# Four-layer graph network forward pass with similarity edges and graph attention

A Trainium2 kernel in Tile, and a series of changes to it. Each change is traced through the code, then its result is given.

The kernel runs four graph layers over nodes cut into tiles of 128: `late`, `range(15)` and `sets` fit T = 22 tiles in NG = 6 groups, the last tile having TAIL rows, fewer than 128. In the degree sums and `aggregate`, rows of `adjT` arrive through pinned DMAs on the sync queue into the four rotating slots of tag `big`, or into `res` tiles that stay for reuse. The tensor engine accumulates six column blocks in the PSUM banks `acc0` to `acc5`, and the vector and scalar engines copy them out and apply normalisation and activations. The attention layer sorts nodes by score through `order_d`, builds a `table` of partial sums at the sorted knots and interpolates between two gathered rows. Waits are derived from tile accesses; a tile takes its slot at its first write and frees it after its last access, and `pin` keeps chosen instructions in program order.

## The inputs

The reference program's inputs, by name, type and shape:

~~~text
x: float32 [2708, 128]
adj: float32 [2708, 2708]
L0_gnn_W1: float32 [128, 128]
L0_gnn_b1: float32 [128]
L0_gnn_W2: float32 [128, 128]
L0_gnn_b2: float32 [128]
L1_gnn_W: float32 [128, 128]
L1_gnn_a: float32 [1, 256]
L2_gnn_W_self: float32 [128, 128]
L2_gnn_W_neigh: float32 [128, 128]
L3_gnn_kernel: float32 [128, 128]
L3_gnn_bias: float32 [128]
~~~

## The kernel

This version passes the check below.

~~~python
from contextlib import ExitStack
import concourse.bass as bass
import concourse.tile as tile
from concourse.ap import dram_disjoint_views
from concourse import mybir
from concourse.masks import make_identity
from concourse._compat import with_exitstack
F32 = mybir.dt.float32
U32 = mybir.dt.uint32
BF16 = mybir.dt.bfloat16
AF = mybir.ActivationFunctionType
ALU = mybir.AluOpType
AX = mybir.AxisListType
PSUM = bass.MemoryType.PSUM
DRAM = bass.MemoryType.DRAM
P = 128
TOPK = 4
PER = P - 2
BIG = float(2**23)
@with_exitstack
def kernel_body(
    ctx: ExitStack,
    tc: tile.TileContext,
    x: bass.AP,
    adjT: bass.AP,
    l0_w1: bass.AP,
    l0_b1: bass.AP,
    l0_w2: bass.AP,
    l0_b2: bass.AP,
    l1_w: bass.AP,
    l1_a: bass.AP,
    l2_ws: bass.AP,
    l2_wn: bass.AP,
    l3_k: bass.AP,
    l3_b: bass.AP,
    out: bass.AP,
):
    nc = tc.nc
    N, D = x.shape
    assert D == P
    T = -(-N // P)
    TAIL = N - (T - 1) * P
    KBS = [(k0, min(512, N - k0)) for k0 in range(0, N, 512)]
    NKB = len(KBS)
    GROUPS = [(t, min(t + 4, T)) for t in range(0, T, 4)]
    L0_RES = 5
    TAIL_RES = 6
    def width(t):
        return TAIL if t == T - 1 else P
    def cols(t):
        return slice(t * P, t * P + width(t))
    consts = ctx.enter_context(tc.tile_pool(name="consts", bufs=1))
    keep = ctx.enter_context(tc.tile_pool(name="keep", bufs=1))
    small = ctx.enter_context(tc.tile_pool(name="small", bufs=2))
    lay = ctx.enter_context(tc.tile_pool(name="lay", bufs=1))
    big = ctx.enter_context(tc.tile_pool(name="big", bufs=4))
    dram = ctx.enter_context(tc.tile_pool(name="dram", bufs=1, space=DRAM))
    ps_s = ctx.enter_context(tc.tile_pool(name="ps_s", bufs=2, space=PSUM))
    ps_a = ctx.enter_context(tc.tile_pool(name="ps_a", bufs=1, space=PSUM))
    ident = consts.tile([P, P], F32, name="ident")
    make_identity(nc, ident)
    ones = consts.tile([P, P], F32, name="ones")
    nc.vector.memset(ones, 1.0)
    ln_eps = consts.tile([P, 1], F32, name="ln_eps")
    nc.vector.memset(ln_eps, 1e-5)
    d2_eps = consts.tile([P, 1], F32, name="d2_eps")
    nc.vector.memset(d2_eps, 1e-10)
    xs = keep.tile([P, T, D], F32, name="xs")
    nc.vector.memset(xs[:, T - 1, :], 0.0)
    nc.scalar.dma_start(xs[:, : T - 1, :], x[: (T - 1) * P, :].rearrange("(t p) f -> p t f", p=P))
    nc.scalar.dma_start(xs[:TAIL, T - 1, :], x[(T - 1) * P :, :])
    def load_w(name, w):
        t = consts.tile([P, P], F32, name=name)
        nc.scalar.dma_start(t, w)
        return t
    def load_b(name, b):
        t = consts.tile([P, P], F32, name=name)
        nc.scalar.dma_start(t, bass.AP(tensor=b.tensor, offset=b.offset, ap=[[0, P], [1, P]]))
        return t
    w1, w2 = load_w("w1", l0_w1), load_w("w2", l0_w2)
    wg = load_w("wg", l1_w)
    ws, wn = load_w("ws", l2_ws), load_w("wn", l2_wn)
    w3 = load_w("w3", l3_k)
    b1, b2, b3 = load_b("b1", l0_b1), load_b("b2", l0_b2), load_b("b3", l3_b)
    a_nat = consts.tile([P, 2], F32, name="a_nat")
    with nc.allow_non_contiguous_dma(reason="256 elements"):
        nc.scalar.dma_start(
            a_nat, bass.AP(tensor=l1_a.tensor, offset=l1_a.offset, ap=[[1, P], [P, 2]])
        )
    ident_b = consts.tile([P, P], BF16, name="ident_b")
    nc.vector.tensor_copy(ident_b, ident)
    ones_b = consts.tile([P, P], BF16, name="ones_b")
    nc.vector.memset(ones_b, 1.0)
    node_id = consts.tile([P, T], F32, name="node_id")
    nc.gpsimd.iota(node_id, [[P, T]], base=0, channel_multiplier=1, allow_small_or_imprecise_dtypes=True)
    behind = consts.tile([P, T], F32, name="behind")
    nc.gpsimd.iota(behind[:, : T - 1], [[-P, T - 1]], base=N - P, channel_multiplier=0, allow_small_or_imprecise_dtypes=True)
    nc.vector.memset(behind[:, T - 1 :], 0.0)
    starts = consts.tile([P, T - 1], F32, name="starts")
    nc.gpsimd.iota(starts, [[PER, T - 1]], base=PER, channel_multiplier=0, allow_small_or_imprecise_dtypes=True)
    forty = consts.tile([P, 1], F32, name="forty")
    nc.vector.memset(forty, 40.0)
    zero = consts.tile([P, 2 * T], F32, name="zero")
    nc.vector.memset(zero, 0.0)
    tri = consts.tile([P, P], BF16, name="tri")
    nc.gpsimd.affine_select(
        out=tri, in_=ones_b, pattern=[[-1, P]], compare_op=ALU.is_ge, fill=0.0, base=0, channel_multiplier=1
    )
    pick = ident[:, 0:2]
    one_b = ones_b[:, 0:1]
    order_d = dram.tile([P * T, 2], F32, name="order_d")
    nowhere = consts.tile([P, T, 2], F32, name="nowhere")
    nc.vector.memset(nowhere[:, :, 0:1], 1e6)
    nc.vector.memset(nowhere[:, :, 1:2], -1e5)
    nc.scalar.dma_start(order_d.rearrange("(p t) c -> p t c", t=T), nowhere)
    LAST = -(-(N - (T - 1) * PER + 3) // 16) * 16
    HALF = KBS[NKB // 2][0]
    table = dram.tile([P * (T - 1) + LAST, N + 1], F32, name="table")
    turn = [0]
    def evacuate(dst, src):
        turn[0] ^= 1
        if turn[0]:
            nc.vector.tensor_copy(dst, src)
        else:
            nc.scalar.copy(dst, src)
    def pin(ins):
        return tc.keep_in_program_order(ins)
    def acc(b):
        return ps_a.tile([P, 512], F32, name=f"acc{b}")
    def span(g):
        return slice(GROUPS[g][0] * P, min(GROUPS[g][1] * P, N))
    def layernorm_relu(dst, g):
        t0, t1 = GROUPS[g]
        n = t1 - t0
        st = small.tile([P, 4, 6], F32, name="ln_st")
        mv = small.tile([P, 4, 2], F32, name="ln_mv")
        rs = small.tile([P, 4], F32, name="ln_rs")
        for t in range(t0, t1):
            nc.vector.bn_stats(st[:, t - t0, :], xs[:, t, :])
            nc.vector.bn_aggr(mv[:, t - t0, :], st[:, t - t0, :])
        root = nc.scalar.activation(rs[:, :n], mv[:, :n, 1], AF.Sqrt, bias=ln_eps)
        nc.vector.reciprocal(rs[:, :n], rs[:, :n])
        nm = small.tile([P, 4], F32, name="ln_nm")
        nc.vector.scalar_tensor_tensor(
            nm[:, :n], mv[:, :n, 0], -1.0, rs[:, :n], op0=ALU.mult, op1=ALU.mult
        )
        for t in range(t0, t1):
            o = t - t0
            nc.scalar.activation(
                dst[:, t, :],
                xs[:, t, :],
                AF.Relu,
                scale=rs[:, o : o + 1],
                bias=nm[:, o : o + 1],
            )
        return root
    def scale_nodes(dst, src, v, t0, t1):
        nc.vector.tensor_tensor(
            dst[:, t0:t1, :],
            src[:, t0:t1, :],
            v[:, t0:t1, None].to_broadcast([P, t1 - t0, D]),
            ALU.mult,
        )
    def inv_sqrt(name, v):
        r = small.tile([P, T], F32, name=name + "_s")
        nc.scalar.activation(r, v, AF.Sqrt)
        d = keep.tile([P, T], F32, name=name)
        nc.vector.reciprocal(d, r)
        return d
    def transposed(dst, src, g, copy=evacuate):
        t0, t1 = GROUPS[g]
        p = ps_s.tile([P, 512], F32, name="ps")
        for t in range(t0, t1):
            o = (t - t0) * P
            nc.tensor.transpose(
                p[:, o : o + width(t)], src[: width(t), t, :], ident[: width(t), : width(t)]
            )
        copy(dst[:, span(g)], p[:, : span(g).stop - span(g).start])
    def node_product(srcT, w, g, use, behind=False):
        t0, t1 = GROUPS[g]
        p = ps_s.tile([P, 4, P], F32, name="ps")
        for t in range(t0, t1):
            if w is None:
                nc.tensor.transpose(p[: width(t), t - t0, :], srcT[:, cols(t)], ident)
            else:
                mm = nc.tensor.matmul(
                    p[: width(t), t - t0, :], srcT[:, cols(t)], w, start=True, stop=True
                )
                if behind and t == t0:
                    pin(mm)
        for t in range(t0, t1):
            use(t, p[: width(t), t - t0, :])
    resident = {}
    pools = {}
    def chunk(i):
        if i in resident:
            return resident[i]
        if i >= T - pools["n"]:
            c = resident[i] = pools["res"].tile([P, N + 1], F32, name=f"res{i}")
        else:
            c = big.tile([P, N + 1], F32, name="chunk", tag="big")
        pin(nc.sync.dma_start(c[: width(i), :N], adjT[i * P : i * P + width(i), :]))
        return c
    def aggregate(y, done, more=None, kept=0):
        out = [acc(b) for b in range(NKB)]
        last = T - pools["n"]
        def product(i, b):
            k0, n = KBS[b]
            w = width(i)
            nc.tensor.matmul(
                out[b][:, :n],
                y[:w, i, :],
                chunk(i)[:w, k0 : k0 + n],
                start=(i == 0),
                stop=(i == T - 1),
            )
        for i in range(last):
            if more is not None:
                more(i)
            resident[i] = chunk(i)
            for b in range(NKB):
                product(i, b)
            if i < last - kept:
                del resident[i]
            if i % 2 and last + i // 2 < T:
                chunk(last + i // 2)
        if more is not None:
            for i in range(last, T):
                more(i)
        for b in range(NKB):
            for i in range(last, T):
                product(i, b)
            if b:
                done(b - 1, out)
        done(NKB - 1, out)
    NG = len(GROUPS)
    degs = keep.tile([P, T], F32, name="degs")
    nc.vector.memset(degs, 1.0)
    rows_open = ExitStack()
    res_rows = rows_open.enter_context(tc.tile_pool(name="rows", bufs=1))
    pools.update(res=res_rows, n=L0_RES)
    l0 = ExitStack()
    res = l0.enter_context(tc.tile_pool(name="l0_res", bufs=1))
    sums = [ps_s.tile([P, 512], F32, name="ps") for _ in range(2)]
    h0 = lay.tile([P, T, D], F32, name="h0", tag="Z")
    h0T = lay.tile([P, N], F32, name="h0T", tag="T")
    y1 = lay.tile([P, T, D], F32, name="y1", tag="Y")
    hw2 = lay.tile([P, T, D], F32, name="hw2", tag="H")
    nc.vector.memset(y1[:, T - 1, :], 0.0)
    nc.vector.memset(hw2[:, T - 1, :], 0.0)
    def weighted(g, part):
        t0, t1 = GROUPS[g]
        if part == 0:
            p = acc(g % 2)
            for t in range(t0, t1):
                o = (t - t0) * P
                mm = nc.tensor.transpose(
                    p[:, o : o + width(t)], h0[: width(t), t, :], ident[: width(t), : width(t)]
                )
                if t == t0:
                    pin(mm)
            nc.scalar.copy(h0T[:, span(g)], p[:, : span(g).stop - span(g).start])
            return
        dst, w = ((y1, w1), (hw2, w2))[part - 1]
        p = acc(2 * part + g % 2)
        for t in range(t0, t1):
            o = (t - t0) * P
            mm = nc.tensor.matmul(
                p[: width(t), o : o + P], h0T[:, cols(t)], w, start=True, stop=True
            )
            if t == t0:
                pin(mm)
        for a, e, n in ((t0, min(t1, T - 1), P), (max(t0, T - 1), t1, TAIL)):
            if a < e:
                (nc.scalar.copy, nc.vector.tensor_copy)[part - 1](
                    dst[:n, a:e, :],
                    p[:n, (a - t0) * P : (e - t0) * P].rearrange("p (t f) -> p t f", f=P),
                )
    for g in range(NG):
        layernorm_relu(h0, g)
    for i in range(T):
        c = chunk(i)
        w = width(i)
        if 3 <= i < 3 + 3 * NG:
            weighted((i - 3) // 3, i % 3)
        for b, (k0, n) in enumerate(KBS):
            g = 32 * (b % 4)
            nc.tensor.matmul(
                sums[b // 4][g : g + 32, :n],
                ones[:w, :32],
                c[:w, k0 : k0 + n],
                start=(i == 0),
                stop=(i == T - 1),
            )
    sum_rows = lay.tile([P, 1024], F32, name="sum_rows", tag="U")
    for half, p0, p1 in ((0, 0, 128), (1, 0, 32 * (NKB - 5)), (1, 32 * (NKB - 5), 32 * (NKB - 4))):
        n = KBS[4 * half + p0 // 32][1]
        evacuate(sum_rows[p0:p1, 512 * half : 512 * half + n], sums[half][p0:p1, :n])
    pd = [acc(j) for j in range(4)]
    for b, (t0, t1) in enumerate(GROUPS):
        j = b % 4
        for t in range(t0, t1):
            o = 512 * (b // 4) + P * (t % 4)
            nc.tensor.matmul(
                pd[j][: width(t), t : t + 1],
                sum_rows[32 * j : 32 * j + 1, o : o + width(t)],
                ones[32 * j : 32 * j + 1, :1],
                start=True,
                stop=True,
            )
    for b, (t0, t1) in enumerate(GROUPS):
        e = min(t1, T - 1)
        evacuate(degs[:, t0:e], pd[b % 4][:, t0:e])
    evacuate(degs[:TAIL, T - 1 :], pd[(NG - 1) % 4][:TAIL, T - 1 : T])
    dinv = inv_sqrt("dinv", degs)
    nc.gpsimd.tensor_tensor(xs, xs, b2[:, None, :].to_broadcast([P, T, D]), ALU.add)
    for t0, t1 in GROUPS:
        scale_nodes(y1, y1, dinv, t0, t1)
    uT = lay.tile([P, N], F32, name="u1T", tag="U")
    z = lay.tile([P, T, D], F32, name="z", tag="Z")
    zT = lay.tile([P, N], F32, name="zT", tag="T")
    sq = keep.tile([P, T, 1], F32, name="sq")
    parts = res.tile([P, T, 3], BF16, name="parts")
    rest = res.tile([P, T, 2], F32, name="rest")
    sq_rows = res.tile([3, N], BF16, name="sq_rows")
    nc.vector.memset(z[:, T - 1, :], 0.0)
    def make_z(t, p):
        w = width(t)
        nc.vector.scalar_tensor_tensor(
            z[:w, t, :], p, dinv[:w, t : t + 1], b1[:w, :], op0=ALU.mult, op1=ALU.add
        )
    def to_z(g, s1):
        t0, t1 = GROUPS[g]
        k0, n = KBS[g]
        evacuate(uT[:, k0 : k0 + n], s1[g][:, :n])
        node_product(uT, None, g, make_z)
        zv = z[:, t0:t1, :]
        nc.vector.scalar_tensor_tensor(zv, zv, 0.1, zv, op0=ALU.mult, op1=ALU.max)
        for t in range(t0, t1):
            junk = small.tile([P, D], F32, name="junk")
            nc.scalar.activation(junk, z[:, t, :], AF.Square, accum_out=sq[:, t, :])
        transposed(zT, z, g)
        r0, r1, r2 = sq[:, t0:t1, :], rest[:, t0:t1, 0:1], rest[:, t0:t1, 1:2]
        b0, b1_, b2_ = (parts[:, t0:t1, c : c + 1] for c in range(3))
        nc.vector.tensor_scalar(b0, r0, -0.5, None, op0=ALU.mult)
        nc.vector.scalar_tensor_tensor(r1, r0, -0.5, b0, op0=ALU.mult, op1=ALU.subtract)
        nc.vector.tensor_copy(b1_, r1)
        nc.vector.tensor_tensor(r2, r1, b1_, ALU.subtract)
        nc.vector.tensor_copy(b2_, r2)
        p = ps_s.tile([P, 512], F32, name="ps")
        for t in range(t0, t1):
            o = (t - t0) * P
            w = width(t)
            nc.tensor.matmul(
                p[:3, o : o + w], parts[:w, t, :], ident_b[:w, :w], start=True, stop=True
            )
        evacuate(sq_rows[:, span(g)], p[:3, : span(g).stop - span(g).start])
    aggregate(y1, to_z)
    wgT = consts.tile([P, P], F32, name="wgT")
    wga = consts.tile([P, 2], F32, name="wga")
    rep = consts.tile([P, P], F32, name="rep")
    wrow = consts.tile([P, P], F32, name="wrow")
    p = ps_s.tile([P, 512], F32, name="ps")
    pin(nc.tensor.transpose(p[:, :P], wg, ident))
    nc.vector.tensor_copy(wgT, p[:, :P])
    p = ps_s.tile([P, 512], F32, name="ps")
    nc.tensor.matmul(p[:, :2], wgT, a_nat, start=True, stop=True)
    nc.vector.tensor_copy(wga, p[:, :2])
    nc.vector.tensor_scalar(rep, ones, wga[:, 1:2], None, op0=ALU.mult)
    nc.tensor.matmul(
        p[:, P : 2 * P], wga[:, 1:2].to_broadcast([P, P]), ident, start=True, stop=True
    )
    nc.vector.tensor_copy(wrow, p[:, P : 2 * P])
    top_v = res.tile([P, T, 8], F32, name="top_v")
    top_i = res.tile([P, T, 8], U32, name="top_i")
    strips = []
    nc.vector.memset(top_v[:, T - 1, :], 0.0)
    for t in range(T):
        w = width(t)
        s = big.tile([P, N + 1], F32, name="strip", tag="big")[:, :N]
        zz = [acc(b) for b in range(NKB)]
        for b, (k0, n) in enumerate(KBS):
            mm = nc.tensor.matmul(
                zz[b][:w, :n], zT[:, cols(t)], zT[:, k0 : k0 + n], start=True, stop=False
            )
            if t == 1 and b == 0:
                pin(mm)
        for b, (k0, n) in enumerate(KBS):
            nc.tensor.matmul(
                zz[b][:w, :n], ones_b[:3, :w], sq_rows[:, k0 : k0 + n], start=False, stop=True
            )
            nc.scalar.copy(s[:w, k0 : k0 + n], zz[b][:w, :n])
        strips.append(s)
        nc.vector.max(top_v[:w, t, :], s[:w, :])
        if t < T - 2:
            nc.vector.max_index(top_i[:w, t, :], top_v[:w, t, :], s[:w, :])
    near_u = res.tile([P, T, TOPK], U32, name="near_u")
    near_t = small.tile([P, T, TOPK], U32, name="near_t")
    def row_numbers(w, t0, t1):
        i, q, u = (v[:w, t0:t1, :TOPK] for v in (top_i, near_t, near_u))
        nc.vector.tensor_scalar(q, i, 7, None, op0=ALU.logical_shift_right)
        nc.vector.tensor_scalar(u, i, 127, None, op0=ALU.bitwise_and)
        nc.vector.scalar_tensor_tensor(u, u, float(T), q, op0=ALU.mult, op1=ALU.add)
    def find_last(t):
        w = width(t)
        pin(nc.vector.max_index(top_i[:w, t, :], top_v[:w, t, :], strips[t][:w, :]))
    sim = res.tile([P, T, TOPK], F32, name="sim")
    pin(
        nc.vector.scalar_tensor_tensor(
            sim, top_v[:, :, :TOPK], -2.0, sq.to_broadcast([P, T, TOPK]), op0=ALU.mult, op1=ALU.add
        )
    )
    pin(nc.vector.tensor_scalar(sim, sim, 0.0, None, op0=ALU.max))
    nc.scalar.activation(sim, sim, AF.Sqrt, bias=d2_eps)
    nc.scalar.activation(sim, sim, AF.Exp, scale=-0.5)
    find_last(T - 2)
    row_numbers(P, 0, T - 1)
    deg2 = small.tile([P, T, 1], F32, name="deg2")
    pin(nc.vector.tensor_reduce(deg2, sim, AX.X, ALU.add))
    deg2s = small.tile([P, T], F32, name="deg2s")
    pin(nc.vector.tensor_tensor(deg2s, deg2[:, :, 0], degs, ALU.add))
    dinv2 = inv_sqrt("dinv2", deg2s)
    y2 = lay.tile([P, T, D], F32, name="y2", tag="Y")
    ydr = dram.tile([P * T, D], F32, name="ydr")
    for i in range(2):
        resident[i] = chunk(i)
    for t0, t1 in ((0, T // 2), (T // 2, T)):
        for t in range(t0, t1):
            if t % 2:
                nc.scalar.mul(y2[:, t, :], hw2[:, t, :], dinv2[:, t : t + 1])
            else:
                nc.vector.tensor_scalar(
                    y2[:, t, :], hw2[:, t, :], dinv2[:, t : t + 1], None, op0=ALU.mult
                )
        pin(
            nc.sync.dma_start(
                ydr.rearrange("(p t) f -> p t f", t=T)[:, t0:t1, :], y2[:, t0:t1, :]
            )
        )
    find_last(T - 1)
    row_numbers(TAIL, T - 1, T)
    simd = res.tile([P, T, TOPK], F32, name="simd")
    nc.vector.tensor_tensor(
        simd, sim, dinv2[:, :, None].to_broadcast([P, T, TOPK]), ALU.mult
    )
    def add_near(t, late=False):
        w = width(t)
        for k in range(TOPK):
            g = res.tile([P, D], F32, name="gath", bufs=24)
            nc.gpsimd.indirect_dma_start(
                out=g[:w, :],
                out_offset=None,
                in_=ydr[:, :],
                in_offset=bass.IndirectOffsetOnAxis(ap=near_u[:w, t, k : k + 1], axis=0),
            )
            term = nc.vector.scalar_tensor_tensor(
                xs[:w, t, :],
                g[:w, :],
                simd[:w, t, k : k + 1],
                xs[:w, t, :],
                op0=ALU.mult,
                op1=ALU.add,
            )
            if late and k == 0:
                pin(term)
    def vec(name, n=T, dt=F32):
        return keep.tile([P, n], dt, name=name)
    u2T = lay.tile([P, N], F32, name="u2T", tag="U")
    h1 = lay.tile([P, T, D], F32, name="h1", tag="H")
    hT = lay.tile([P, N], F32, name="h1T", tag="T")
    row_all = lay.tile([P, N], F32, name="row_all", tag="Z")
    r_nat, c_nat = vec("r_nat"), vec("c_nat")
    nc.vector.memset(r_nat[:, T - 1 :], -1e30)
    nc.vector.memset(c_nat[:, T - 1 :], -1e30)
    def add_l0(t, p):
        w = width(t)
        nc.vector.scalar_tensor_tensor(
            xs[:w, t, :], p, dinv2[:w, t : t + 1], xs[:w, t, :], op0=ALU.mult, op1=ALU.add
        )
    def to_x1(g, s2):
        k0, n = KBS[g]
        nc.scalar.copy(u2T[:, k0 : k0 + n], s2[g][:, :n])
        node_product(u2T, None, g, add_l0)
    own = keep.tile([P, T, P], BF16, name="own")
    r_ps = []
    def terms(g):
        t0, t1 = GROUPS[g]
        k0, n = KBS[g]
        if not r_ps:
            r_ps.append(acc(0))
        transposed(hT, h1, g, nc.scalar.copy)
        p = ps_s.tile([P, 512], F32, name="ps")
        nc.tensor.matmul(p[:, :n], rep, hT[:, k0 : k0 + n], start=True, stop=True)
        nc.scalar.copy(row_all[:, k0 : k0 + n], p[:, :n])
        for t in range(t0, t1):
            nc.tensor.transpose(
                r_ps[0][: width(t), t : t + 1], row_all[:1, cols(t)], ident[:1, :1]
            )
        nc.vector.tensor_copy(r_nat[:, t0:t1], r_ps[0][:, t0:t1])
    def last_terms(g):
        t0, t1 = GROUPS[g]
        k0, n = KBS[g]
        prod = res.tile([P, 4, D], F32, name="prod")
        nc.vector.tensor_tensor(
            prod[:, : t1 - t0, :],
            h1[:, t0:t1, :],
            wrow[:, None, :].to_broadcast([P, t1 - t0, D]),
            ALU.mult,
        )
        e = min(t1, T - 1)
        nc.vector.tensor_reduce(r_nat[:, t0:e], prod[:, : e - t0, :], AX.X, ALU.add)
        if e < t1:
            nc.vector.tensor_reduce(
                r_nat[:TAIL, e:t1], prod[:TAIL, e - t0 : t1 - t0, :], AX.X, ALU.add
            )
        p = ps_s.tile([P, 512], F32, name="ps")
        for t in range(t0, t1):
            w = width(t)
            o = (t - t0) * P
            nc.tensor.transpose(
                p[:, o : o + w], r_nat[:w, t : t + 1].to_broadcast([w, P]), ident[:w, :w]
            )
        return nc.scalar.copy(row_all[:, k0 : k0 + n], p[:, :n])
    c_ps = []
    def column_terms(g):
        if not c_ps:
            c_ps.append(acc(1))
        for t in range(*GROUPS[g]):
            pin(
                nc.tensor.matmul(
                    c_ps[0][: width(t), t : t + 1], hT[:, cols(t)], wga[:, 0:1], start=True, stop=True
                )
            )
    def own_tiles(g, pool):
        t0, t1 = GROUPS[g]
        for c0, c1, w in ((t0, min(t1, T - 1), P), (max(t0, T - 1), t1, TAIL)):
            n = c1 - c0
            if n <= 0:
                continue
            rows_ = row_all[:w, c0 * P : c0 * P + n * w].rearrange("p (t f) -> p t f", f=w)
            mine = r_nat[:w, c0:c1, None].to_broadcast([w, n, w])
            eq = pool.tile([P, 4, P], BF16, name="eq", tag="spare")[:w, :n, :w]
            pin(nc.vector.tensor_tensor(eq, rows_, mine, ALU.is_equal))
            nc.vector.tensor_tensor(
                eq, eq, tri[:w, None, :w].to_broadcast([w, n, w]), ALU.mult
            )
            o = own[:w, c0:c1, :w]
            nc.vector.tensor_tensor(o, rows_, mine, ALU.is_le)
            nc.vector.tensor_tensor(o, o, eq, ALU.subtract)
    late = {0: (15,), 1: (16,), 2: (17,), 3: (18, 19), 4: ()}
    def done_l0(g, s2):
        to_x1(g, s2)
        if g < NG - 1:
            layernorm_relu(h1, g)
            for t in late[g]:
                add_near(t, late=True)
        if 1 <= g < NG - 1:
            terms(g - 1)
        if g == NG - 1:
            last_terms(g - 1)
        if g > 2:
            column_terms(g - 3)
        if g in (2, 3):
            own_tiles(g - 2, res)
    for t in range(15):
        add_near(t)
    aggregate(y2, done_l0, kept=4)
    transposed(hT, h1, NG - 2, nc.scalar.copy)
    column_terms(NG - 3)
    for t in range(GROUPS[-1][0], T):
        add_near(t, late=True)
    layernorm_relu(h1, NG - 1)
    last_row = last_terms(NG - 1)
    transposed(hT, h1, NG - 1, nc.scalar.copy)
    column_terms(NG - 2)
    with tc.issue_after(last_row.ins):
        tables = nc.scalar.preload_act_table_set("natural_log_exp_and_others")
    l0.close()
    l1 = ExitStack()
    flags = l1.enter_context(tc.tile_pool(name="l1_flags", bufs=3))
    spare = l1.enter_context(tc.tile_pool(name="l1_spare", bufs=1))
    row_turn = [0]
    def rowtile(name):
        i = row_turn[0]
        row_turn[0] = (i + 1) % L0_RES
        return res_rows.tile([P, N + 1], F32, name=name, tag=f"res{T - L0_RES + i}")
    cnt, cn = (acc(2), acc(3)), (acc(4), acc(5))
    def node_max(name, v, p):
        hi = small.tile([P, 1], F32, name="hi_n")
        nc.vector.tensor_reduce(hi, v, AX.X, ALU.max)
        nc.tensor.matmul(p, hi.to_broadcast([P, P]), ident, start=True, stop=True)
        top = vec(name, 1)
        nc.vector.tensor_reduce(top, p, AX.X, ALU.max)
        return top
    rmax = node_max("rmax", r_nat, r_ps[0][:, 256:384])
    r_n = vec("r_n")
    nc.vector.tensor_scalar(r_n, r_nat, rmax, None, op0=ALU.subtract)
    w_n = vec("w_n")
    with tc.issue_after(tables.ins):
        nc.scalar.activation(w_n, r_n, AF.Exp, scale=0.01)
    pay = keep.tile([P, T, 2], F32, name="pay")
    nc.vector.tensor_copy(pay[:, :, 0], node_id)
    nc.vector.tensor_copy(pay[:, :, 1], r_n)
    later = vec("later")
    nc.vector.memset(later[:, T - 1 :], 0.0)
    to_u = vec("to_u", dt=U32)
    seen = lay.tile([P, N], BF16, name="seen", tag="H")
    apart = dram_disjoint_views(order_d[:, :], T)
    tot = [ps_s.tile([P, 512], F32, name="ps") for _ in range(2)]
    QUARTER = N // 4
    SPLIT = QUARTER // 2
    assert N % 4 == 0
    def place(t):
        w = width(t)
        rt = r_nat[:w, t : t + 1]
        a, e = t * P, t * P + w
        def count(mask, c0, c1, first):
            b = c0 // 512
            g = 32 * (b % 4)
            nc.tensor.matmul(
                cnt[b // 4][g : g + 32, c0 - 512 * b : c1 - 512 * b],
                ones_b[:w, :32],
                mask,
                start=(t == 0 and first),
                stop=(c1 == e and c1 in (512 * b + 512, N)),
            )
        count(own[:w, t, :w], a, e, True)
        if e < N:
            mk = flags.tile([P, N], BF16, name="mask")
            if t in (2, 6):
                nc.vector.tensor_scalar(
                    mk[:w, e:],
                    row_all[:w, e:],
                    rt,
                    0.0,
                    op0=ALU.is_le,
                    op1=ALU.add,
                    accum_out=later[:w, t : t + 1],
                )
            else:
                nc.vector.tensor_scalar(mk[:w, e:], row_all[:w, e:], rt, None, op0=ALU.is_le)
                nc.scalar.activation(
                    seen[:w, e:], mk[:w, e:], AF.Copy, accum_out=later[:w, t : t + 1]
                )
            for b, (k0, n) in enumerate(KBS):
                c0, c1 = max(e, k0), k0 + n
                if c0 < c1:
                    count(mk[:w, c0:c1], c0, c1, k0 > a)
    def places_of(b):
        t0, t1 = GROUPS[b]
        n = KBS[b][1]
        g = 32 * (b % 4)
        mine = spare.tile([P, 512], F32, name="mine", bufs=2)
        nc.vector.tensor_copy(mine[g : g + 1, :n], cnt[b // 4][g : g + 1, :n])
        for t in range(t0, t1):
            w = width(t)
            o = (t - t0) * P
            nc.tensor.matmul(
                cn[b % 2][:w, t : t + 1],
                mine[g : g + 1, o : o + w],
                ones[g : g + 1, :1],
                start=True,
                stop=True,
            )
        nc.vector.tensor_tensor(
            later[:, t0:t1], behind[:, t0:t1], later[:, t0:t1], ALU.subtract
        )
        for c0, c1, w in ((t0, min(t1, T - 1), P), (max(t0, T - 1), t1, TAIL)):
            if c0 < c1:
                nc.vector.tensor_tensor(
                    to_u[:w, c0:c1], cn[b % 2][:w, c0:c1], later[:w, c0:c1], ALU.add
                )
        for t in range(t0, t1):
            w = width(t)
            nc.gpsimd.indirect_dma_start(
                out=apart[t],
                out_offset=bass.IndirectOffsetOnAxis(ap=to_u[:w, t : t + 1], axis=0),
                in_=pay[:w, t, :],
                in_offset=None,
            )
    here = sorted(resident)
    todo = here + [t for t in range(T) if t not in resident]
    assert len(here) == 4 + L0_RES
    def total_chunk(t, n):
        if t in resident:
            return resident.pop(t)
        if n < 2:
            c = lay.tile([P, N], F32, name="chunk" + "YU"[n], tag="YU"[n])
        elif n < 6:
            c = big.tile([P, N + 1], F32, name="chunk", tag="big")
        else:
            c = rowtile("chunk")
        w = width(t)
        pin(nc.sync.dma_start(c[:w, :N], adjT[t * P : t * P + w, :]))
        return c
    def total(x_):
        t = todo[x_]
        w = width(t)
        c = early.pop(t, None) or total_chunk(t, x_ - len(here))
        for half in range(2):
            for g in range(4):
                k0 = QUARTER * g + SPLIT * half
                n = (SPLIT, QUARTER - SPLIT)[half]
                nc.tensor.matmul(
                    tot[half][32 * g : 32 * g + 32, :n],
                    w_n[:w, t : t + 1].to_broadcast([w, 32]),
                    c[:w, k0 : k0 + n],
                    start=(x_ == 0),
                    stop=(x_ == T - 1),
                )
    early = {todo[len(here) + n]: total_chunk(todo[len(here) + n], n) for n in range(2)}
    def node_terms():
        column_terms(NG - 1)
        nc.vector.tensor_copy(c_nat[:, : T - 1], c_ps[0][:, : T - 1])
        nc.vector.tensor_copy(c_nat[:TAIL, T - 1 :], c_ps[0][:TAIL, T - 1 : T])
        cmax = node_max("cmax", c_nat, c_ps[0][:, 384:512])
        nc.vector.tensor_scalar(cmx, cmax, rmax, -1.0, op0=ALU.add, op1=ALU.mult)
        c_n = vec("c_n")
        nc.vector.tensor_scalar(c_n, c_nat, rmax, None, op0=ALU.add)
        nc.vector.tensor_scalar(hb, c_n, 0.0, -0.495, op0=ALU.max, op1=ALU.mult)
        nc.scalar.activation(s_n, c_n, AF.Exp, scale=0.99)
        nc.scalar.activation(sig, hb, AF.Exp)
    cmx = vec("cmx", 1)
    s_n, sig, hb = vec("s_n"), vec("sig"), vec("hb")
    done = 0
    for t in range(T):
        place(t)
        if t % 4 == 3 or t == T - 1:
            places_of(t // 4)
        if t in (2, 5, 8, 11):
            own_tiles(2 + t // 3, spare)
        if t == 14:
            node_terms()
        if 1 <= t <= len(here) + 2 or t % 2 == 0 and t:
            total(done)
            done += 1
    moving = []
    def row_place():
        m = big.tile([P, N + 1], F32, name="mov", tag="big")
        moving.append(m)
        return m
    first = row_place()
    pin(nc.vector.memset(first[0:1, :N], 0.0))
    nc.vector.memset(first[:, N : N + 1], 0.0)
    nc.vector.memset(first[0:1, N : N + 1], 1.0)
    for x_ in range(done, T):
        total(x_)
    assert not resident
    sg = lay.tile([P, N], BF16, name="sg", tag="H")
    signs = vec("signs")
    nc.vector.memset(signs[:, T - 1 :], 0.0)
    def signs_of(t):
        w = width(t)
        pin(
            nc.scalar.activation(
                sg[:w, :],
                row_all[:w, :],
                AF.Sign,
                bias=c_nat[:w, t : t + 1],
                accum_out=signs[:w, t : t + 1],
            )
        )
    for t in range(4):
        signs_of(t)
    def places(q, n):
        ge = spare.tile([P, T, n, T - 1], F32, name="ge", tag="spare")
        nc.vector.tensor_tensor(
            ge,
            q[:, :, :, None].to_broadcast([P, T, n, T - 1]),
            starts[:, None, None, :].to_broadcast([P, T, n, T - 1]),
            ALU.is_ge,
        )
        qt = small.tile([P, T, n], F32, name="qt")
        nc.vector.tensor_reduce(qt, ge, AX.X, ALU.add)
        return qt
    srtT = keep.tile([T, P, 2], F32, name="srtT")
    nc.vector.memset(srtT[:, :2, 0:1], 1e6)
    nc.vector.memset(srtT[:, :2, 1:2], -1e5)
    nc.gpsimd.dma_start(srtT[:, 2:, :], order_d[: T * PER, :].rearrange("(t f) c -> t f c", f=PER))
    p = acc(0)
    pin(nc.tensor.transpose(p[:PER, :T], srtT[:, 2:, 0], ident[:T, :T]))
    pin(nc.tensor.transpose(p[:, T : 2 * T], srtT[:, :, 1], ident[:T, :T]))
    src_u, rs = vec("src_u", dt=U32), vec("rs")
    nc.vector.tensor_copy(src_u[:PER, :], p[:PER, :T])
    nc.vector.tensor_copy(rs, p[:, T : 2 * T])
    def fetch(t):
        m = moving[t] if t < len(moving) else row_place()
        if t:
            pin(nc.vector.memset(m[:, N : N + 1], 0.0))
        nc.gpsimd.indirect_dma_start(
            out=m[2:, :N],
            out_offset=None,
            in_=adjT[:, :],
            in_offset=bass.IndirectOffsetOnAxis(ap=src_u[:PER, t : t + 1], axis=0),
            bounds_check=N - 1,
            oob_is_err=False,
        )
    tots = spare.tile([P, QUARTER], F32, name="tots", tag="spare")
    for half in range(2):
        x0 = tots[:, SPLIT * half : (SPLIT, QUARTER)[half]]
        nc.scalar.copy(x0, tot[half][:, : x0.shape[1]])
        nc.vector.scalar_tensor_tensor(x0, x0, 0.0, x0, op0=ALU.is_equal, op1=ALU.add)
    for g in range(4):
        (nc.scalar, nc.sync)[g % 2].dma_start(
            first[1:2, QUARTER * g : QUARTER * (g + 1)], tots[32 * g : 32 * g + 1, :]
        )
    for t in range(3):
        fetch(t)
    wk = vec("wk")
    nc.vector.scalar_tensor_tensor(wk, degs, 0.0, w_n, op0=ALU.not_equal, op1=ALU.mult)
    pw, nw, kn = vec("pw"), vec("nw"), vec("kn")
    nc.scalar.activation(pw, rs, AF.Exp)
    nc.scalar.activation(nw, rs, AF.Exp, scale=0.01)
    nc.vector.tensor_scalar(kn, rs, cmx, None, op0=ALU.max)
    nc.scalar.activation(kn, kn, AF.Exp, scale=-0.99)
    nc.vector.tensor_scalar(pw, pw, pick[:, 0:1], None, op0=ALU.add)
    nc.vector.tensor_scalar(nw, nw, -1.0, pick[:, 1:2], op0=ALU.mult, op1=ALU.add)
    wt = lay.tile([P, T, P], F32, name="wt", tag="U")
    nc.vector.tensor_copy(wt[:, :, 0], pw)
    nc.vector.tensor_copy(wt[:, :, 1], nw)
    for t0, t1 in GROUPS:
        p = acc(1 + t0 // 4 % 5)
        for t in range(t0, t1):
            o = (t - t0) * P
            mm = nc.tensor.matmul(
                p[:, o : o + P],
                kn[:, t : t + 1].to_broadcast([P, P]),
                ident,
                start=True,
                stop=True,
            )
            if t == t0:
                pin(mm)
        for t in range(t0, t1):
            o = (t - t0) * P
            nc.scalar.activation(
                wt[:, t, 2:],
                p[:, o + 2 : o + P],
                AF.Relu,
                scale=pw[:, t : t + 1],
                bias=nw[:, t : t + 1],
            )
    xw = lay.tile([P, T, D], F32, name="xw", tag="Y")
    def keep_xw(t, p):
        nc.vector.tensor_copy(xw[: width(t), t, :], p)
    q = keep.tile([P, T, 2], F32, name="q")
    hi_u, lo_u = vec("hi_u", dt=U32), vec("lo_u", dt=U32)
    def row_places():
        nc.vector.tensor_scalar(q[:, :, 0], signs, 0.5, N / 2 - 0.25, op0=ALU.mult, op1=ALU.add)
        nc.vector.tensor_scalar(q[:, :, 0], q[:, :, 0], BIG, None, op0=ALU.add)
        nc.vector.tensor_scalar(q[:, :, 0], q[:, :, 0], -BIG, None, op0=ALU.add)
        nc.vector.tensor_scalar(q[:, :, 1], q[:, :, 0], -1.0, None, op0=ALU.add)
        qt = places(q, 2)
        nc.vector.scalar_tensor_tensor(q, qt, 2.0, q, op0=ALU.mult, op1=ALU.add)
        nc.vector.tensor_scalar(hi_u, q[:, :, 0], 2.0, None, op0=ALU.add)
        nc.vector.tensor_scalar(lo_u, q[:, :, 1], 2.0, None, op0=ALU.add)
    EKBS = KBS[:-1] + [(KBS[-1][0], KBS[-1][1] + 1)]
    nc.sync.dma_start(table[:2, :], moving[0][:2, :])
    for t in range(T):
        if t + 3 < T:
            fetch(t + 3)
        o = rowtile("knots")
        for b, (k0, n) in enumerate(EKBS):
            p = acc(b)
            nc.tensor.matmul(
                p[:, :n], wt[:, t, :], moving[t][:, k0 : k0 + n], start=True, stop=True
            )
            if t < T - 1:
                nc.vector.tensor_copy(moving[t + 1][:2, k0 : k0 + n], p[:2, :n])
            (nc.vector.tensor_copy if b in (2, 5) else nc.scalar.copy)(o[:, k0 : k0 + n], p[:, :n])
        if t + 4 < T:
            signs_of(t + 4)
        if t == T - 3:
            row_places()
        if t % 3 == 2 and t // 3 < NG:
            node_product(hT, wg, t // 3, keep_xw, behind=True)
        s0 = 0 if t else 2
        if t < T - 1:
            nc.sync.dma_start(table[t * P + s0 : (t + 1) * P, :], o[s0:, :])
    for c in (slice(0, HALF), slice(HALF, N + 1)):
        nc.sync.dma_start(table[(T - 1) * P : (T - 1) * P + LAST, c], o[:LAST, c])
    pin(nc.vector.tensor_scalar(row_all, row_all, rmax, 0.99, op0=ALU.subtract, op1=ALU.mult))
    pin(nc.scalar.activation(row_all, row_all, AF.Exp, bias=forty))
    inv_s, hb40 = vec("inv_s"), vec("hb40")
    nc.scalar.activation(inv_s, hb, AF.Exp, scale=2.0, bias=forty)
    nc.vector.tensor_scalar(hb40, hb, -1.0, -40.0, op0=ALU.mult, op1=ALU.add)
    l1.close()
    rows_open.close()
    pools.clear()
    l1 = ExitStack()
    fin = l1.enter_context(tc.tile_pool(name="l1_fin", bufs=1))
    py = [acc(b) for b in range(NKB)]
    rows, factors = {}, {}
    def fetch_rows(t):
        w = width(t)
        lo = big.tile([P, N + 1], F32, name="lo", tag="big")
        hi = fin.tile([P, N + 1], F32, name="hi", bufs=6)
        for dst, idx in ((lo, lo_u), (hi, hi_u)):
            nc.gpsimd.indirect_dma_start(
                out=dst[:w, :],
                out_offset=None,
                in_=table[:, :],
                in_offset=bass.IndirectOffsetOnAxis(ap=idx[:w, t : t + 1], axis=0),
            )
        rows[t] = lo, hi
    def interpolation(ts):
        n = len(ts)
        v = small.tile([P, 2, 5], F32, name="lam", bufs=3)
        if width(ts[-1]) < P:
            nc.vector.memset(v, 1.0)
        d, up, lam, kap = (v[:, :n, c : c + 1] for c in range(4))
        for x_, t in enumerate(ts):
            w = width(t)
            lo, hi = rows[t]
            e_lo, e_hi = lo[:w, N : N + 1], hi[:w, N : N + 1]
            pin(
                nc.vector.tensor_scalar(
                    v[:w, x_, 0:1], e_hi, e_lo, 1e-37, op0=ALU.subtract, op1=ALU.max
                )
            )
            nc.vector.tensor_tensor(v[:w, x_, 1:2], s_n[:w, t : t + 1], e_lo, ALU.subtract)
            factors[t] = v[:w, x_, 3:4], v[:w, x_, 4:5]
        nc.vector.reciprocal(d, d)
        nc.vector.tensor_tensor(lam, up, d, ALU.mult)
        nc.vector.tensor_scalar(lam, lam, 1e-25, 1.0, op0=ALU.max, op1=ALU.min)
        nc.vector.reciprocal(kap, lam)
        pin(nc.vector.tensor_scalar(kap, kap, -1.0, None, op0=ALU.add))
        for x_, t in enumerate(ts):
            nc.scalar.mul(v[:, x_, 4:5], v[:, x_, 2:3], sig[:, t : t + 1])
    def parts_of(t):
        return [slice(0, HALF), slice(HALF, N)] if t < 1 or t >= T - 2 else [slice(0, N)]
    def divided(t):
        w = width(t)
        lo, hi = rows[t]
        kap, sc = factors[t]
        for c in parts_of(t):
            num = hi[:w, c]
            pin(
                nc.vector.scalar_tensor_tensor(
                    num, lo[:w, c], kap, num, op0=ALU.mult, op1=ALU.add
                )
            )
            nc.scalar.activation(num, num, AF.Ln, scale=sc)
            nc.scalar.activation(num, num, AF.Exp, scale=-1.0, bias=hb40[:w, t : t + 1])
    def weighed(t):
        w = width(t)
        att = rows[t][1]
        for c in parts_of(t):
            pin(
                nc.vector.scalar_tensor_tensor(
                    att[:w, c],
                    row_all[:w, c],
                    inv_s[:w, t : t + 1],
                    att[:w, c],
                    op0=ALU.max,
                    op1=ALU.mult,
                )
            )
        for b, (k0, n) in enumerate(KBS):
            nc.tensor.matmul(
                py[b][:, :n],
                xw[:w, t, :],
                att[:w, k0 : k0 + n],
                start=(t == 0),
                stop=(t == T - 1),
            )
    sets = [(t,) for t in range(4)] + [(t, t + 1) for t in range(4, T, 2)]
    for ts in sets:
        for t in ts:
            fetch_rows(t)
        interpolation(ts)
        for t in ts:
            divided(t)
            if t:
                weighed(t - 1)
    weighed(T - 1)
    l1.close()
    tl = ctx.enter_context(ExitStack())
    pools.update(res=tl.enter_context(tc.tile_pool(name="t_res", bufs=1)), n=TAIL_RES)
    yT = lay.tile([P, N], F32, name="yT", tag="U")
    attended = lay.tile([P, T, D], F32, name="attended", tag="Y")
    for b, (k0, n) in enumerate(KBS):
        evacuate(yT[:, k0 : k0 + n], py[b][:, :n])
    def attend(t, p):
        w = width(t)
        nc.vector.tensor_scalar(attended[:w, t, :], p, wk[:w, t : t + 1], None, op0=ALU.mult)
    def ahead(step, lead):
        def more(i):
            if i == 0:
                for g in range(min(lead + 1, NG)):
                    step(g)
            elif i % 4 == 0 and i // 4 + lead < NG:
                step(i // 4 + lead)
        return more
    rdeg = keep.tile([P, T], F32, name="rdeg")
    nc.vector.tensor_scalar(rdeg, degs, 1.0, None, op0=ALU.max)
    nc.vector.reciprocal(rdeg, rdeg)
    u3T = lay.tile([P, N], F32, name="u3T", tag="U")
    h2 = lay.tile([P, T, D], F32, name="h2", tag="H")
    h2T = lay.tile([P, N], F32, name="h2T", tag="T")
    def add_x(t, p):
        w = width(t)
        nc.vector.tensor_tensor(xs[:w, t, :], p, xs[:w, t, :], ALU.add)
    def to_h2(g, s3):
        k0, n = KBS[g]
        evacuate(u3T[:, k0 : k0 + n], s3[g][:, :n])
        node_product(u3T, None, g, add_x)
        layernorm_relu(h2, g)
    aggregate(attended, to_h2, ahead(lambda g: node_product(yT, None, g, attend), 1))
    def own(i):
        if i % 2 == 0 and 4 <= i < 4 + 2 * NG:
            g = (i - 4) // 2
            transposed(h2T, h2, g)
            node_product(h2T, ws, g, add_x)
    u4T = lay.tile([P, N], F32, name="u4T", tag="U")
    h3 = lay.tile([P, T, D], F32, name="h3", tag="Y")
    def add_l2(t, p):
        w = width(t)
        nc.vector.scalar_tensor_tensor(
            xs[:w, t, :], p, rdeg[:w, t : t + 1], xs[:w, t, :], op0=ALU.mult, op1=ALU.add
        )
    def to_h3(g, s4):
        k0, n = KBS[g]
        evacuate(u4T[:, k0 : k0 + n], s4[g][:, :n])
        node_product(u4T, wn, g, add_l2)
        layernorm_relu(h3, g)
    aggregate(h2, to_h3, own)
    u5T = lay.tile([P, N], F32, name="u5T", tag="Z")
    def add_l3(t, p):
        w = width(t)
        r = small.tile([P, D], F32, name="l3")
        nc.vector.tensor_tensor(r[:w, :], p, b3[:w, :], ALU.add)
        nc.vector.scalar_tensor_tensor(
            xs[:w, t, :], r[:w, :], 0.0, xs[:w, t, :], op0=ALU.max, op1=ALU.add
        )
        if t == T - 1:
            nc.sync.dma_start(out[t * P :, :], xs[:w, t, :])
        if t % 4 == 3 or t == T - 2:
            t0 = t - t % 4
            nc.sync.dma_start(
                out[t0 * P : (t + 1) * P, :].rearrange("(t p) f -> p t f", p=P),
                xs[:, t0 : t + 1, :],
            )
    def to_out(g, s5):
        k0, n = KBS[g]
        evacuate(u5T[:, k0 : k0 + n], s5[g][:, :n])
        node_product(u5T, w3, g, add_l3)
    aggregate(h3, to_out)
_INS = [
    "x",
    "adj",
    "L0_gnn_W1",
    "L0_gnn_b1",
    "L0_gnn_W2",
    "L0_gnn_b2",
    "L1_gnn_W",
    "L1_gnn_a",
    "L2_gnn_W_self",
    "L2_gnn_W_neigh",
    "L3_gnn_kernel",
    "L3_gnn_bias",
]
def kernel(**inputs):
    import numpy as _np
    import concourse.bacc as _bacc
    import concourse.tile as _tile
    from concourse import mybir as _mybir
    from concourse.bass_utils import run_bass_kernel_spmd as _run
    nc = _bacc.Bacc("TRN2", target_bir_lowering=False, num_devices=1)
    arrays, args = {}, []
    for name in _INS:
        a = _np.asarray(inputs[name])
        a = _np.ascontiguousarray(a.T if name == "adj" else a)
        arrays[f"in_{name}_dram"] = a
        args.append(
            nc.dram_tensor(
                f"in_{name}_dram", a.shape, _mybir.dt.from_np(a.dtype), kind="ExternalInput"
            ).ap()
        )
    o = nc.dram_tensor(
        "out_0_dram", tuple(inputs["x"].shape), _mybir.dt.float32, kind="ExternalOutput"
    ).ap()
    with _tile.TileContext(nc) as tc:
        kernel_body(tc, *args, o)
    r = _run(nc, [arrays], core_ids=[0])
    return r.results[0]["out_0_dram"]
~~~

## The check

Each version is built for the chip and then run in the instruction-level simulator with its race detector on. The run must end, and the outputs must be finite and agree with the reference within bounds. A version can fail by a data race (a PSUM bank conflict among them), a semaphore race, a deadlock, NaN or inf, wrong values, a read of memory that it has not written, or a refusal by the build. The simulator fills memory that was never written with NaN and refuses most reads of bytes that still belong to an earlier tile. Tile gives a tile its slot at its first write; tiles of one tag take their slots in the order in which the code first writes them, while other ready work may be reordered; a deadlock over slots is found when the kernel is built.

## Change 1, to the kernel above

~~~diff
--- before.py
+++ after.py
@@ -57,6 +57,25 @@
     dram = ctx.enter_context(tc.tile_pool(name="dram", bufs=1, space=DRAM))
     ps_s = ctx.enter_context(tc.tile_pool(name="ps_s", bufs=2, space=PSUM))
     ps_a = ctx.enter_context(tc.tile_pool(name="ps_a", bufs=1, space=PSUM))
+    def pin(ins):
+        return tc.keep_in_program_order(ins)
+    resident = {}
+    pools = {}
+    def chunk(i):
+        if i in resident:
+            return resident[i]
+        if i >= T - pools["n"]:
+            c = resident[i] = pools["res"].tile([P, N + 1], F32, name=f"res{i}")
+        else:
+            c = big.tile([P, N + 1], F32, name="chunk", tag="big")
+        pin(nc.sync.dma_start(c[: width(i), :N], adjT[i * P : i * P + width(i), :]))
+        return c
+    rows_open = ExitStack()
+    res_rows = rows_open.enter_context(tc.tile_pool(name="rows", bufs=1))
+    pools.update(res=res_rows, n=L0_RES)
+    FIRST = 4
+    for i in range(FIRST):
+        resident[i] = chunk(i)
     ident = consts.tile([P, P], F32, name="ident")
     make_identity(nc, ident)
     ones = consts.tile([P, P], F32, name="ones")
@@ -71,11 +90,11 @@
     nc.scalar.dma_start(xs[:TAIL, T - 1, :], x[(T - 1) * P :, :])
     def load_w(name, w):
         t = consts.tile([P, P], F32, name=name)
-        nc.scalar.dma_start(t, w)
+        nc.gpsimd.dma_start(t, w)
         return t
     def load_b(name, b):
         t = consts.tile([P, P], F32, name=name)
-        nc.scalar.dma_start(t, bass.AP(tensor=b.tensor, offset=b.offset, ap=[[0, P], [1, P]]))
+        nc.gpsimd.dma_start(t, bass.AP(tensor=b.tensor, offset=b.offset, ap=[[0, P], [1, P]]))
         return t
     w1, w2 = load_w("w1", l0_w1), load_w("w2", l0_w2)
     wg = load_w("wg", l1_w)
@@ -84,7 +103,7 @@
     b1, b2, b3 = load_b("b1", l0_b1), load_b("b2", l0_b2), load_b("b3", l3_b)
     a_nat = consts.tile([P, 2], F32, name="a_nat")
     with nc.allow_non_contiguous_dma(reason="256 elements"):
-        nc.scalar.dma_start(
+        nc.gpsimd.dma_start(
             a_nat, bass.AP(tensor=l1_a.tensor, offset=l1_a.offset, ap=[[1, P], [P, 2]])
         )
     ident_b = consts.tile([P, P], BF16, name="ident_b")
@@ -112,7 +131,7 @@
     nowhere = consts.tile([P, T, 2], F32, name="nowhere")
     nc.vector.memset(nowhere[:, :, 0:1], 1e6)
     nc.vector.memset(nowhere[:, :, 1:2], -1e5)
-    nc.scalar.dma_start(order_d.rearrange("(p t) c -> p t c", t=T), nowhere)
+    nc.gpsimd.dma_start(order_d.rearrange("(p t) c -> p t c", t=T), nowhere)
     LAST = -(-(N - (T - 1) * PER + 3) // 16) * 16
     HALF = KBS[NKB // 2][0]
     table = dram.tile([P * (T - 1) + LAST, N + 1], F32, name="table")
@@ -123,8 +142,6 @@
             nc.vector.tensor_copy(dst, src)
         else:
             nc.scalar.copy(dst, src)
-    def pin(ins):
-        return tc.keep_in_program_order(ins)
     def acc(b):
         return ps_a.tile([P, 512], F32, name=f"acc{b}")
     def span(g):
@@ -190,17 +207,6 @@
                     pin(mm)
         for t in range(t0, t1):
             use(t, p[: width(t), t - t0, :])
-    resident = {}
-    pools = {}
-    def chunk(i):
-        if i in resident:
-            return resident[i]
-        if i >= T - pools["n"]:
-            c = resident[i] = pools["res"].tile([P, N + 1], F32, name=f"res{i}")
-        else:
-            c = big.tile([P, N + 1], F32, name="chunk", tag="big")
-        pin(nc.sync.dma_start(c[: width(i), :N], adjT[i * P : i * P + width(i), :]))
-        return c
     def aggregate(y, done, more=None, kept=0):
         out = [acc(b) for b in range(NKB)]
         last = T - pools["n"]
@@ -236,9 +242,6 @@
     NG = len(GROUPS)
     degs = keep.tile([P, T], F32, name="degs")
     nc.vector.memset(degs, 1.0)
-    rows_open = ExitStack()
-    res_rows = rows_open.enter_context(tc.tile_pool(name="rows", bufs=1))
-    pools.update(res=res_rows, n=L0_RES)
     l0 = ExitStack()
     res = l0.enter_context(tc.tile_pool(name="l0_res", bufs=1))
     sums = [ps_s.tile([P, 512], F32, name="ps") for _ in range(2)]
@@ -292,26 +295,30 @@
                 start=(i == 0),
                 stop=(i == T - 1),
             )
+        if i < FIRST:
+            del resident[i]
     sum_rows = lay.tile([P, 1024], F32, name="sum_rows", tag="U")
     for half, p0, p1 in ((0, 0, 128), (1, 0, 32 * (NKB - 5)), (1, 32 * (NKB - 5), 32 * (NKB - 4))):
         n = KBS[4 * half + p0 // 32][1]
         evacuate(sum_rows[p0:p1, 512 * half : 512 * half + n], sums[half][p0:p1, :n])
-    pd = [acc(j) for j in range(4)]
-    for b, (t0, t1) in enumerate(GROUPS):
-        j = b % 4
-        for t in range(t0, t1):
-            o = 512 * (b // 4) + P * (t % 4)
-            nc.tensor.matmul(
-                pd[j][: width(t), t : t + 1],
-                sum_rows[32 * j : 32 * j + 1, o : o + width(t)],
-                ones[32 * j : 32 * j + 1, :1],
-                start=True,
-                stop=True,
-            )
-    for b, (t0, t1) in enumerate(GROUPS):
-        e = min(t1, T - 1)
-        evacuate(degs[:, t0:e], pd[b % 4][:, t0:e])
-    evacuate(degs[:TAIL, T - 1 :], pd[(NG - 1) % 4][:TAIL, T - 1 : T])
+    for g0, g1 in [(0, 4)] + [(b, b + 1) for b in range(4, NKB)]:
+        pd = acc(max(g0 - 3, 0))
+        r0, r1 = 32 * (g0 % 4), 32 * (g0 % 4 + g1 - g0)
+        e = min(4 * g1, T)
+        for c in range(min(4, e - 4 * g0)):
+            w = min(width(4 * b + c) for b in range(g0, g1))
+            o = 512 * (g0 // 4) + P * c
+            nc.tensor.transpose(
+                pd[:w, P * c : P * c + r1 - r0], sum_rows[r0:r1, o : o + w], ident[r0:r1, r0:r1]
+            )
+        pv = pd.rearrange("p (c g r) -> p g c r", c=4, g=4)[:, : g1 - g0, :, 0]
+        m = min(e, T - 1) - 4 * g0
+        nc.vector.tensor_copy(
+            degs[:, 4 * g0 : 4 * g0 + m].rearrange("p (g c) -> p g c", g=g1 - g0),
+            pv[:, :, : m // (g1 - g0)],
+        )
+        if e == T:
+            nc.vector.tensor_copy(degs[:TAIL, T - 1 :], pd[:TAIL, P * m : P * m + 1])
     dinv = inv_sqrt("dinv", degs)
     nc.gpsimd.tensor_tensor(xs, xs, b2[:, None, :].to_broadcast([P, T, D]), ALU.add)
     for t0, t1 in GROUPS:
~~~

The change issues the first four `adjT` chunk loads ahead of the setup, moves the weight, bias, `a_nat` and `order_d` DMAs to the gpsimd queue, and builds `degs` from transposes of `sum_rows`. Two things are to be checked: whether each `degs` column is copied from the `pd` column holding its node tile's sums, and whether the preloaded chunks leave `resident` and free their `big` slots for `chunk(4)` onward.

The `sums` matmuls put block b on 32 equal rows, so row 32·(b % 4) of `sum_rows` serves block b. Pair (0, 4) transposes rows 0–127 into `acc(0)` for c = 0 to 3. Column 128c + 32g then holds tile 4g + c, which `pv` picks for `degs` column 4g + c. Pair (4, 5) uses rows 0–31 and `acc(1)`; columns 0, 128, 256 and 384 go to tiles 16–19. Pair (5, 6) uses rows 32–63 and `acc(2)` with c = 0 and 1. There m is 1, so column 0 goes to tile 20 and `pd[:TAIL, P * m : P * m + 1]` to tile 21. Every copied column comes from its own tile's transpose.

`chunk(0)` to `chunk(3)` fill the four `big` slots. In iteration i below 4, the matmuls read the stored tile and `del resident[i]` follows. `aggregate` must load tiles 0–3 anew, so these matmuls are the last readers. `chunk(4)` needs only the matmuls of iteration 0, and `chunk(5)` those of iteration 1. Tiles 17–21 alone stay in `resident`, on their own `rows` tags, so no wait closes a circle.

Verdict: it passes the check.

Result: the version passed the check.

## Change 2, on top of change 1

~~~diff
--- before.py
+++ after.py
@@ -284,8 +284,8 @@
     for i in range(T):
         c = chunk(i)
         w = width(i)
-        if 3 <= i < 3 + 3 * NG:
-            weighted((i - 3) // 3, i % 3)
+        if i >= FIRST and i < FIRST + 3 * NG:
+            weighted((i - FIRST) // 3, (i - FIRST) % 3)
         for b, (k0, n) in enumerate(KBS):
             g = 32 * (b % 4)
             nc.tensor.matmul(
~~~

The change starts the `weighted` steps at iteration `FIRST` instead of 3 and takes both the group and the part from `i - FIRST`. Two things are to be checked: whether all `3 * NG` steps still fall inside `range(T)`, so that every group of `y1` and `hw2` is written, and whether each group still runs parts 0, 1 and 2 in order on its `acc` banks.

Six groups need 3 * 6 = 18 steps, and T is 22. The condition `i >= FIRST and i < FIRST + 3 * NG` holds for i = 4 to 21, and 21 is the last iteration. There the call is `weighted(5, 2)`, which writes tile 20 of `hw2` on 128 rows and tile 21 on TAIL rows, as `weighted(5, 1)` did for `y1`. The memsets of `y1[:, T - 1, :]` and `hw2[:, T - 1, :]` had zeroed the remaining rows. Both tiles are therefore complete before `scale_nodes` reads `y1`.

With k = i - 4, the group is k // 3 and the part is k % 3, so each group runs 0, 1, 2 in three consecutive iterations. Part 0 fills `h0T[:, span(g)]` through `acc(g % 2)`. Parts 1 and 2 read that span and use `acc(2 * part + g % 2)`. A bank returns six iterations later as a new tile of a one-slot tag, so its first write waits for the earlier copy out. Afterwards `pd` takes banks 0, 1 and 2, last copied out in iterations 16, 19 and 17. `weighted` reads no chunk, so the release of `big` slots is untouched.

Verdict: it passes the check.

Result: the version passed the check.

## Change 3, to the kernel above

~~~diff
--- before.py
+++ after.py
@@ -783,6 +783,11 @@
     src_u, rs = vec("src_u", dt=U32), vec("rs")
     nc.vector.tensor_copy(src_u[:PER, :], p[:PER, :T])
     nc.vector.tensor_copy(rs, p[:, T : 2 * T])
+    moving = []
+    def row_place():
+        m = big.tile([P, N + 1], F32, name="mov", tag="big")
+        moving.append(m)
+        return m
     def fetch(t):
         m = moving[t] if t < len(moving) else row_place()
         if t:
@@ -795,11 +800,15 @@
             bounds_check=N - 1,
             oob_is_err=False,
         )
+    first = row_place()
     tots = spare.tile([P, QUARTER], F32, name="tots", tag="spare")
     for half in range(2):
         x0 = tots[:, SPLIT * half : (SPLIT, QUARTER)[half]]
         nc.scalar.copy(x0, tot[half][:, : x0.shape[1]])
         nc.vector.scalar_tensor_tensor(x0, x0, 0.0, x0, op0=ALU.is_equal, op1=ALU.add)
+    nc.vector.memset(first[0:1, :N], 0.0)
+    nc.vector.memset(first[:, N : N + 1], 0.0)
+    nc.vector.memset(first[0:1, N : N + 1], 1.0)
     for g in range(4):
         (nc.scalar, nc.sync)[g % 2].dma_start(
             first[1:2, QUARTER * g : QUARTER * (g + 1)], tots[32 * g : 32 * g + 1, :]
~~~

The change defines `moving` and `row_place` a second time after the sort readback and takes a second `first` tile there, with unpinned memsets. Two things are to be checked: whether the second `first` gets a `big` slot in tag order, given the earlier `first` and the pinned memsets in `fetch`, and whether `fetch`, the `tots` DMAs and the `table` loop all use the new, fully written `first`.

Sixteen `total` calls run inside the `place` loop. Those with x_ = 11 to 14 load the four `big` chunks; `total(15)` and the six after the loop use `rowtile`. The tag order is therefore four chunks, the old `first`, the new `first`, then the tiles of `fetch(1)`, `fetch(2)` and `fetch(3)`. The old `first` takes the slot freed by `total(11)`, and its three memsets are its only accesses. The next four tiles need the three slots freed by `total(12)` to `total(14)` and the old `first`'s own. All these releases stand earlier in the code and wait for no memset in `fetch`, so every tile gets its slot.

`fetch` looks up `moving` when it is called, so `moving[0]` is the new tile and `fetch(1)` appends index 1. The name `first` in the `tots` DMAs is the new tile too. Row 0 and column N come from the memsets, columns 0 to N - 1 of row 1 from four DMAs of `QUARTER` columns, and rows 2–127 from the gather of `fetch(0)`. The `table[:2, :]` DMA and the first matmuls read a fully written tile.

Verdict: it passes the check.

Result: the version passed the check.

## Change 4, on top of change 1

~~~diff
--- before.py
+++ after.py
@@ -301,24 +301,31 @@
     for half, p0, p1 in ((0, 0, 128), (1, 0, 32 * (NKB - 5)), (1, 32 * (NKB - 5), 32 * (NKB - 4))):
         n = KBS[4 * half + p0 // 32][1]
         evacuate(sum_rows[p0:p1, 512 * half : 512 * half + n], sums[half][p0:p1, :n])
-    for g0, g1 in [(0, 4)] + [(b, b + 1) for b in range(4, NKB)]:
-        pd = acc(max(g0 - 3, 0))
-        r0, r1 = 32 * (g0 % 4), 32 * (g0 % 4 + g1 - g0)
-        e = min(4 * g1, T)
-        for c in range(min(4, e - 4 * g0)):
-            w = min(width(4 * b + c) for b in range(g0, g1))
-            o = 512 * (g0 // 4) + P * c
-            nc.tensor.transpose(
-                pd[:w, P * c : P * c + r1 - r0], sum_rows[r0:r1, o : o + w], ident[r0:r1, r0:r1]
-            )
-        pv = pd.rearrange("p (c g r) -> p g c r", c=4, g=4)[:, : g1 - g0, :, 0]
-        m = min(e, T - 1) - 4 * g0
+    pd = [acc(half) for half in range(2)]
+    for half, groups in ((0, 4), (1, NG - 4)):
+        for c in range(4):
+            o = 512 * half + P * c
+            g0 = 0
+            while g0 < groups:
+                g1, w = g0, min(P, max(0, N - 512 * (4 * half + g0) - P * c))
+                while g1 < groups and min(P, max(0, N - 512 * (4 * half + g1) - P * c)) == w:
+                    g1 += 1
+                if w:
+                    r0, r1 = 32 * g0, 32 * g1
+                    nc.tensor.transpose(
+                        pd[half][:w, P * c + r0 : P * c + r1],
+                        sum_rows[r0:r1, o : o + w],
+                        ident[r0:r1, r0:r1],
+                    )
+                g0 = g1
+    for half, groups in ((0, 4), (1, (T - 1) // 4 - 4)):
         nc.vector.tensor_copy(
-            degs[:, 4 * g0 : 4 * g0 + m].rearrange("p (g c) -> p g c", g=g1 - g0),
-            pv[:, :, : m // (g1 - g0)],
-        )
-        if e == T:
-            nc.vector.tensor_copy(degs[:TAIL, T - 1 :], pd[:TAIL, P * m : P * m + 1])
+            degs[:, 16 * half : 16 * half + 4 * groups].rearrange("p (g c) -> p g c", c=4),
+            pd[half].rearrange("p (c g r) -> p g c r", c=4, g=4)[:, :groups, :, 0],
+        )
+    for t in range((T - 1) // 4 * 4, T):
+        j = P * (t % 4) + 32 * (t // 4 - 4)
+        nc.vector.tensor_copy(degs[: width(t), t : t + 1], pd[1][: width(t), j : j + 1])
     dinv = inv_sqrt("dinv", degs)
     nc.gpsimd.tensor_tensor(xs, xs, b2[:, None, :].to_broadcast([P, T, D]), ALU.add)
     for t0, t1 in GROUPS:
~~~

The change gathers the `degs` transposes into two `pd` banks, merging adjacent row groups of equal width, and copies full groups in bulk and the last tiles singly. Two things are to be checked: whether every `pd` element copied into `degs` was written by the transpose for that node tile, and whether each merged transpose reads only `sum_rows` columns that were evacuated for all its rows.

For `half` 0 all four groups have w = 128, so one 128-row transpose per c fills columns 128c to 128c + 127. For `half` 1 and c = 0, groups 4 and 5 merge over 64 rows. For c = 1 the widths are 128 and TAIL, giving two transposes; for c = 2 and 3 only group 4 remains. Tiles 16–19, 20 and 21 read columns 128c, 32 and 160, all written.

For `half` 0, rows 0–127 were evacuated for 512 columns. The merged read of `half` 1 is `sum_rows[0:64, 512:640]`, and rows 32–63 were evacuated for 128 + TAIL columns, so its input is complete.

The two transposes at c = 1 decide. The first contracts rows 0–31 and writes columns 128–159 on 128 partitions. The second contracts rows 32–63 and writes columns 160–191 on TAIL partitions. Both write `acc(1)` in partitions 0–31. They are consecutive tensor instructions with no wait between them, and the Trainium skill's TensorE page says different row groups run concurrently. Its PSUM page makes two row tiles of one tiling mode writing one bank and quadrant a `PSUM_COLLISION`, measured at four or more columns. Here there are 32, so the chip faults too.

Verdict: it fails with a data race.

Result: the version failed with a data race.

~~~text
PsumBankConflict: PSUM bank conflict (core 0): PE WRITE(acc1_545) and the earlier PE WRITE(acc1_545) both use PSUM bank 5, partitions 0-31, and nothing orders them: the earlier instruction is PE instruction #204 and engine PE is only synchronized with PE instructions through #202. PSUM collision: two Tensor Engine matmuls from different row tiles (stationary operands at SBUF partitions 0 and 32, tiling mode 32x128) write the same PSUM bank quadrant (partitions 0-127 and 0-19) without ordering. The PE array runs different row tiles of one tiling mode concurrently; on trn2 this is NRT error 1004 (PSUM_COLLISION) at 4 or more fp32 columns per matmul and silently wrong sums at 1-2 columns. Order the two with a semaphore wait, or put them on different banks. (neuron-cc's scheduler fences such pairs, in a pass concourse does not run; Tile serializes the accesses to each PSUM bank.)
[cut]
~~~
